# A change to a kernel

A Trainium2 kernel in raw Bass. Each change is traced through the code before it is run; then its result is given, and at the end why.

## The inputs

From the reference program:

~~~python
kernel_name = 'mk_macaron_d1_jaxref_r8_1a96ea'
~~~

The reference program's inputs, by name, type and shape:

~~~text
L0_attn_x: float32 [2, 1024, 128]
L0_attn_W_dkv: float32 [128, 32]
L0_attn_W_uk: float32 [32, 512]
L0_attn_W_uv: float32 [32, 512]
L0_attn_W_dq: float32 [128, 64]
L0_attn_W_uq: float32 [64, 512]
L0_attn_W_qr: float32 [64, 256]
L0_attn_W_kr: float32 [128, 32]
L0_attn_W_out: float32 [512, 128]
L0_attn_idx_wq: float32 [128, 256]
L0_attn_idx_wk: float32 [128, 64]
L0_attn_idx_w: float32 [4]
L0_attn_raw_delta: float32 [16]
L0_ffn_w_qkv: float32 [128, 384]
L0_ffn_w_o: float32 [128, 128]
L0_ffn_g1: float32 [128]
L0_ffn_b1: float32 [128]
L0_ffn_wg: float32 [128, 8]
L0_ffn_w1: float32 [8, 128, 512]
L0_ffn_bb1: float32 [8, 512]
L0_ffn_w2: float32 [8, 512, 128]
L0_ffn_bb2: float32 [8, 128]
L0_ffn_g2: float32 [128]
L0_ffn_b2: float32 [128]
~~~

## The kernel

This version passes the check below. Parts that the changes do not touch are left out, as marked.

~~~python
from contextlib import ExitStack
import numpy as np
import concourse.bass as bass
from concourse import mybir
F32 = mybir.dt.float32
BF16 = mybir.dt.bfloat16
F32R = mybir.dt.float32r
U32 = mybir.dt.uint32
F16 = mybir.dt.float16
ALU = mybir.AluOpType
ACT = mybir.ActivationFunctionType
AX_X = mybir.AxisListType.X
P = 128
B, L, D = 2, 1024, 128
TOK = B * L
NT = TOK // P
TB = L // P
BANK = 512
NG = TOK // BANK
H, HD = 16, 8
PAIRS = B * H // 2
# ... lines 22 to 25 left out
PARTS = 2
STRIP = 32
VW = HD + 1
TILE = 64
PRODS = PARTS * PARTS * HD
MAXROWS = 3
ROWS = PRODS + MAXROWS
RING = 4
# ... lines 34 to 38 left out
BT = 16
NB = B * L // BT
GB = BT // 4
PHASES = B * TB // 2
# ... lines 43 to 51 left out
def far_tile(q):
    return q // 4 * TB + 4 + q % 4
def near_tile(q):
    return q // 4 * TB + 3 - q % 4
# ... lines 56 to 62 left out
def chunks(tile, k):
    tt = tile % TB
# ... lines 65 to 74 left out
def scores_of(s):
    return tile_of(s) % TB * P + LW
# ... lines 77 to 88 left out
        base = PER * (q - 1) - SHIFT
        steps += [(base - 3, 2 * q, "add0"), (base - 1, 2 * q, "add1")]
        steps += [(base + x // 2, 2 * q, x) for x in range(11)] + [(base + 6, 2 * q, "out")]
        steps += [(base + 6, 2 * q + 1, "add0")]
        steps += [(base + 7 + x // 2, 2 * q + 1, x) for x in range(11)] + [(base + 13, 2 * q + 1, "out")]
    return sorted(steps, key=lambda u: u[0])
ONEHOTS = onehots()
OH_AT = {i: [n for n, u in enumerate(ONEHOTS) if u[0] == i] for i in range(NB)}
INDEX = index_units()
# ... lines 98 to 112 stand in the diff
EARLY = 4
HALFWAY = 5
S_RING = 3
PT_RING = 6
TOTAL = UNITS * PAIRS
def first_block(g, kc):
    return [t >= kc for t in QORDER[4 * g:4 * g + 4]].index(True)
def places(u):
    at, out = 0, []
    for g, kc in PASS2[u]:
# ... lines 123 to 127 left out
def diagonals(u):
    return [at for g, kc, p, at in places(u) if QORDER[4 * g + p] == kc]
CUT = [u for u in range(UNITS) if diagonals(u)]
VSIZE = (2 * TB - 1) * VW + STRIP
# ... lines 132 to 155 left out
def rotations():
    theta = (1.0 / np.float32(10000.0) ** (np.float32(2.0) * np.arange(HALF, dtype=np.float32) / np.float32(DR))).astype(np.float32)
    th = np.tile(theta.astype(np.float64), P // HALF)[:, None]
    t = np.arange(L)
# ... lines 160 to 171 left out
def build(nc, ins, const_ap, rot_ap, mask_ap, out):
    at, width = const_layout()
    ffn = {n[7:]: a for n, a in ins.items() if n.startswith("L0_ffn_")}
    attn = {n[8:]: a for n, a in ins.items() if n.startswith("L0_attn_")}
    q_rows = nc.dram_tensor("q_rows", (PAIRS, 2, PARTS, HD, L), F32, kind="Internal").ap()
    k_rows = nc.dram_tensor("k_rows", (PAIRS, 2, HD, PARTS, L), F32, kind="Internal").ap()
    zero_rows = nc.dram_tensor("zero_rows", (MAXROWS, L), F32, kind="Internal").ap()
    wt_rows = nc.dram_tensor("wt_rows", (E, TOK), F32, kind="Internal").ap()
    kv_rows = nc.dram_tensor("kv_rows", (B * L, ROWG), F32, kind="Internal").ap()
    idx_rows = nc.dram_tensor("idx_rows", (PHASES, P * NSEL), F16, kind="Internal").ap()
    with ExitStack() as ctx:
        def sb(name, shape, dt=F32):
            return ctx.enter_context(nc.sbuf_tensor(name, shape, dt))
        def sem(name):
            return ctx.enter_context(nc.semaphore(name))
        twin = [ctx.enter_context(nc.psum_tensor(f"twin{i}", [P, 2 * BANK], F32)) for i in range(4)]
        bank = [twin[i // 2][:, i % 2 * BANK:(i % 2 + 1) * BANK] for i in range(8)]
# ... lines 189 to 193 left out
        ident_b = sb("ident_b", [P, P], BF16)
        mask_qk = sb("mask_qk_b", [P, 4, P], BF16)
        X = sb("X", [P, NT, D])
        XN = sb("XN", [P, NT, D])
        XT = sb("XT", [P, TOK])
        ATT = sb("ATT", [P, NT, D])
        ACC = ATT[:, :, :].rearrange("p t d -> p (t d)")
        HN = sb("HN", [P, NT, D])
# ... lines 202 to 206 left out
        w_qkv = sb("w_qkv", [P, 3 * D])
        w_o = sb("w_o", [P, D])
        wg = sb("wg", [P, E])
        gains = sb("gains", [P, 4, D])
        gain_col = sb("gain_col", [P, 2])
        bb1 = sb("bb1", [P, E, FC])
        bb2 = sb("bb2", [E, D])
# ... lines 214 to 220 left out
        MO = sb("MO", [P, NH * DC // P, D])
# ... lines 222 to 236 left out
        arena = sb("arena", [P, ARENA // 4])
        views = {}
        def view(part, shape, dt=F32, rows=P):
            n = int(np.prod(shape)) * (2 if dt == BF16 else 4) // 4
            off = views.get(part, 0)
            views[part] = off + n
            assert off + n <= ARENA // 4, (part, off + n)
            if dt == F32R:
                return nc.alloc_sbuf_tensor_at(f"{part}_{off}", [rows] + list(shape), dt, offset=arena_at + 4 * off)
            v = arena[0:rows, off:off + n]
            v = v if dt == F32 else v.bitcast(dt)
            if len(shape) == 1:
                return v
            names = "abcd"[:len(shape)]
            sizes = {x: m for x, m in zip(names, shape)}
            return v.rearrange(f"p ({' '.join(names)}) -> p {' '.join(names)}", **sizes)
        views["experts"] = views.get("ffn", 0)
        qparts = view("ffn", (PARTS, TOK), F32R)
        kparts = view("ffn", (PARTS, TOK), F32R)
        H1 = [view("experts", (FC, BANK)) for i in range(2)]
        H1R = [[view("experts", (FC, BANK), F32R) for part in range(2)] for i in range(2)]
        XR = [view("experts", (TOK,), F32R) for part in range(2)]
        W1R = [[view("experts", (F,), F32R) for part in range(2)] for i in range(2)]
        W2R = [[view("experts", (FC, D), F32R) for part in range(2)] for i in range(2)]
        WT = view("experts", (TOK,), rows=E)
        WB = [view("experts", (TOK,)) for i in range(2)]
        YW = [view("experts", (BANK,)) for i in range(2)]
        VA = view("ffn", (PAIRS, 2, TB, VW))
        QB = [view("ffn", (L,), F32R) for i in range(RING)]
        KB = [view("ffn", (L,), F32R) for i in range(RING)]
        VS = [view("ffn", (VSIZE,)) for i in range(RING)]
        OT = view("ffn", (BANK,))
        PT = [view("ffn", (2, BANK)) for i in range(PT_RING)]
# ... lines 270 to 276 stand in the diff
        W2 = [view("ffn", (FC, D)) for i in range(2)]
        QALL = view("sel", (NH, TOK))
        OA = QALL[0:DC]
        RAW = QALL.rearrange("p h t -> p (h t)")
        ROT = QALL[:, NH // 2:, L:]
        CQ = QALL[0:DCQ, NH // 2:NH // 2 + 2, 0:L]
        KL = view("sel", (B, LW + L))
        KVS = view("sel", (NT, ROWG))
        KV64 = view("sel", (NT, DC))
        views["sel2"] = views["tab"] = views["sel"]
        QT = [view("sel", (L,)) for i in range(2)]
        TAB = [view("tab", (8, P), BF16) for part in range(OHPARTS)]
        views["oax"] = views["sel"]
        QI = view("sel", (2, TOK))
        OAX = view("oax", (NH * DC // P, TOK))
        KI = view("sel", (TOK,))
        RLS = view("sel", (4, BANK))
        RL = [RLS[:, i, :] for i in range(4)]
        MASKF = RLS.rearrange("p a n -> p (a n)")[:, 0:5 * 2 * P]
        SC = [view("sel", (L,)) for i in range(2)]
        T1 = SC[0]
        WOUT = SC[1][:, 0:4 * D].rearrange("p (j d) -> p j d", d=D)
        UQT = SC[1][:, 4 * D:6 * D].rearrange("p (j d) -> p j d", d=DCQ)
        UKT = SC[1][:, 6 * D:7 * D].rearrange("p (j d) -> p j d", d=DC)
        UVT = SC[1][:, 7 * D:8 * D].rearrange("p (j d) -> p j d", d=DC)
        G = [view("sel", (GB, ROWG)) for i in range(GR)]
# ... lines 303 to 305 left out
        MU, QRD, QRL = ([t[:, i * L:(i + 1) * L] for i in range(2)] for t in (ATTf, HNf, XNf))
# ... lines 307 to 312 left out
        IDXB = XT[:, :].bitcast(F16)
# ... lines 314 to 319 left out
        oh = sb("oh", [P, 2, NT, E])
        W8 = sb("W8", [P, NT, E])
        spare = sb("spare", [P, 20])
        x_loaded, const_loaded, w_loaded, bb1_loaded, sel_w_loaded = (sem(n) for n in ("x_loaded", "const_loaded", "w_loaded", "bb1_loaded", "sel_w_loaded"))
        setup_done, filled, masks_ready = sem("setup_done"), sem("filled"), sem("masks_ready")
        var_ready, rstd_ready = sem("var_ready"), sem("rstd_ready")
        xn_ready, h_ready = sem("xn_ready"), sem("h_ready")
        turned, xt_ready = sem("turned"), sem("xt_ready")
        qk_done, high_done, low_done = (sem(n) for n in ("qk_done", "high_done", "low_done"))
        zeroed, zero_stored, cut_done = (sem(n) for n in ("zeroed", "zero_stored", "cut_done"))
# ... lines 330 to 336 stand in the diff
        a_done, gelu_done, y_done, acc_done = (sem(n) for n in ("a_done", "gelu_done", "y_done", "acc_done"))
        xr1_ready, xr2_ready, split_done, hr2_done, sum_ready, sum_turned = (sem(n) for n in ("xr1_ready", "xr2_ready", "split_done", "hr2_done", "sum_ready", "sum_turned"))
        wt_stored = sem("wt_stored")
        wb_loaded = [sem(f"wb_loaded{i}") for i in range(2)]
        ew_loaded = [sem(f"ew_loaded{i}") for i in range(2)]
        x_ready = sem("x_ready")
        stored = sem("stored")
        raw_loaded, uqk_turned, uqk_ready, prep_done, prep_ready = (sem(n) for n in ("raw_loaded", "uqk_turned", "uqk_ready", "prep_done", "prep_ready"))
        delta_loaded, sig_ready, ang_ready, trig_ready = (sem(n) for n in ("delta_loaded", "sig_ready", "ang_ready", "trig_ready"))
        qi_done, qi_ready, ki_done, ki_ready = (sem(n) for n in ("qi_done", "qi_ready", "ki_done", "ki_ready"))
# ... lines 347 to 362 left out
        EXP0, PV0, ATT0, GELU0, Y0, ACC0, MAX0, OTURN0, OT0 = S_RING, len(GROUPS), 2, 4, 2, 2, S_RING, 1, 1
        block = ctx.enter_context(nc.Block())
        w1_d, w2_d = ffn["w1"], ffn["w2"].rearrange("e (c p) d -> e p c d", p=P)
        def sp_rows(sp, c, it, buf):
            g = PAIRS * c
            if not isinstance(it, int) or c:
                sp.wait_ge(pv_done, PV0 + len(GROUPS) * (g + it - RING + 1))
            pair = slice(it, it + 1) if isinstance(it, int) else bass.ds(it, 1)
            for s in range(2):
                r = TILE * s
                q = q_rows[pair, s].rearrange("a r d t -> (a r d) t").unsqueeze(1).broadcast_to([PARTS * HD, PARTS, L])
                k = k_rows[pair, s].rearrange("a d r t -> (a d r) t").unsqueeze(0).broadcast_to([PARTS, PARTS * HD, L])
                sp.dma_start(QB[buf][r:r + PRODS, :].bitcast(F32), q).then_inc(rows_loaded[buf], 16)
                sp.dma_start(KB[buf][r:r + PRODS, :].bitcast(F32), k).then_inc(rows_loaded[buf], 16)
                sp.dma_start(QB[buf][r + PRODS:r + ROWS, :].bitcast(F32), zero_rows).then_inc(rows_loaded[buf], 16)
            if isinstance(it, int):
                sp.wait_ge(va_ready, NG * (c + 1))
# ... lines 380 to 385 stand in the diff
            for r in range(PARTS):
                sp.dma_start(q_rows[pairs, :, r].rearrange("j s d t -> (j s) d t"), qparts[:, r, t].bitcast(F32)).then_inc(rows_spilled[b], 16)
            sp.dma_start(k_rows[pairs].rearrange("j s d r t -> (j s d) r t"), kparts[:, :, t].bitcast(F32)).then_inc(rows_spilled[b], 16)
        def sp_expert(sp, c, e, buf):
            if not isinstance(e, int):
                sp.wait_ge(split_done, E * c + e - 1)
            w1e = w1_d[e] if isinstance(e, int) else w1_d[bass.ds(e, 1)].rearrange("a d f -> (a d) f")
            w2e = w2_d[e] if isinstance(e, int) else w2_d[bass.ds(e, 1)].rearrange("a p c d -> p (a c) d")
            sp.dma_start(W1[buf], w1e).then_inc(ew_loaded[buf], 16)
            sp.dma_start(W2[buf], w2e).then_inc(ew_loaded[buf], 16)
        def sp_weights(sp, c, e, buf):
            if not isinstance(e, int):
                sp.wait_ge(acc_done, ACC0 + NG * E * c + NG * (e - 1))
            row = wt_rows[e:e + 1] if isinstance(e, int) else wt_rows[bass.ds(e, 1)]
            sp.dma_start(WB[buf], row.rearrange("a t -> (a t)").partition_broadcast(P)).then_inc(wb_loaded[buf], 16)
        def sp_ffn(sp, c):
# ... lines 402 to 405 left out
            if c == 0:
                sp.wait_ge(zeroed, 1)
                sp.dma_start(zero_rows, PT[0][0:MAXROWS, :, :].rearrange("p s n -> p (s n)")).then_inc(zero_stored, 16)
            sp_spill(sp, c, 0)
            sp.wait_ge(zero_stored, 16)
            sp.wait_ge(rows_spilled[0], (PARTS + 1) * 16 * (c + 1))
            for k in range(RING):
                if k == 2:
                    sp_spill(sp, c, 1)
# ... lines 415 to 423 stand in the diff
            for e in range(2):
                sp_weights(sp, c, e, e)
            with sp.Fori(1, E // 2) as i:
                for k in range(2):
                    sp_expert(sp, c, i * 2 + k, k)
                    sp_weights(sp, c, i * 2 + k, k)
        def sp_sel_loads(sp):
            sp.wait_ge(w_loaded, 16 * 10)
            for dst, src in ((WKV[:, 0:DR], attn["W_kr"]), (WKV[:, DR:DR + HALF], attn["W_kr"][:, HALF:]),
# ... lines 433 to 439 left out
            sp.dma_start(bb1[:, :, :], ffn["bb1"].rearrange("e (f p) -> p e f", p=P), allow_slow_non_contiguous=True).then_inc(bb1_loaded, 16)
# ... lines 441 to 457 left out
        def sp_sel(sp):
# ... lines 459 to 467 left out
            for b in range(B):
                sp.dma_start(kv_rows[b * L:(b + 1) * L].rearrange("(t p) n -> p t n", p=P),
                             KVS[:, b * TB:(b + 1) * TB, :]).then_inc(kv_stored, 16)
            for b in range(B):
                t = b * TB
                sp.dma_start(KV64[0:LW, t + 1:t + TB, :], KVS[LW:P, t:t + TB - 1, 2 * DR:ROWKV]).then_inc(kv64_loaded, 16)
                sp.dma_start(KV64[LW:P, t:t + TB, :], KVS[0:LW, t:t + TB, 2 * DR:ROWKV]).then_inc(kv64_loaded, 16)
                sp.dma_start(KV64[0:LW, t, :], KVS[0:LW, t, 2 * DR:ROWKV]).then_inc(kv64_loaded, 16)
            sp_near(sp, 0)
            for n in range(2 * B):
# ... lines 478 to 480 left out
                for src, row, ready in ((QT, 2 * DR, qt_ready), (QRD, 0, qr_ready), (QRD, DR, qr_ready), (QRL, 3 * DR, qr_ready)):
                    sp.wait_ge(ready, 2 * (n + 1))
                    for h in range(4):
                        sp.dma_start(QALL[row:row + DC, 4 * g + h, b * L:(b + 1) * L], src[n % 2][h * DC:(h + 1) * DC, :]).then_inc(q_placed[n % 2], 16)
# ... lines 485 to 502 left out
        def pool_ffn(pool, c):
# ... lines 504 to 507 left out
            pool_fill(pool, c)
            pool_maxrows(pool, c, 0)
            for u in range(HALFWAY):
                pool_cut(pool, c, 0, 0, u)
            pool_maxrows(pool, c, 1)
            run_steps(pool, pool_step, c)
            for n in (ln + 1, ln + 2):
                pool_rstd(pool, n)
        def pool_fill(pool, c):
            pool.memset(VA[:, :, :, :, HD:VW], 1.0)
# ... lines 518 to 524 stand in the diff
                pool.memset(KB[buf][:, :].bitcast(F32), 0.0)
                pool.drain()
                for s in range(2):
                    pool.memset(KB[buf][TILE * s + PRODS:TILE * s + ROWS, :].bitcast(F32), 1.0)
# ... lines 529 to 535 stand in the diff
            pool.wait_ge(filled, RING * (c + 1))
            pool.wait_ge(top_ready, top)
            if not isinstance(turned_before, int) or turned_before:
                pool.wait_ge(mt_done, turned_before)
            pool.tensor_scalar(parts[0], rowmax[:, :, :], -1.0, None, ALU.mult)
            pool.tensor_scalar(maxrest[:, :, :], rowmax[:, :, :], -1.0, None, ALU.mult)
            pool.drain()
            pool.tensor_tensor(maxrest[:, :, :], maxrest[:, :, :], parts[0], ALU.subtract)
            pool.drain()
            pool.tensor_copy(parts[1], maxrest[:, :, :])
            pool.drain()
            pool.tensor_tensor(parts[2], maxrest[:, :, :], parts[1], ALU.subtract).then_inc(mb_ready, 1)
        def pool_cut(pool, c, it, buf, u):
            if u not in CUT:
                return
            done = EXP0 + TOTAL * c + UNITS * it + u + 1
            if not isinstance(it, int):
                done = pool.to_reg(done)
            pool.wait_ge(filled, RING * (c + 1))
            pool.wait_ge(exp_done, done)
            p = PT[(UNITS * buf + u) % PT_RING]
# ... lines 557 to 560 left out
        def pool_step(pool, c, b, it, buf, left, visit):
            for u in range(HALFWAY, UNITS):
                pool_cut(pool, c, it, buf, u)
            if left >= 1:
                for u in range(HALFWAY):
                    pool_cut(pool, c, it + 1, (buf + 1) % RING, u)
            if left >= 2:
# ... lines 568 to 602 left out
        def pe_pass1(pe, c, it, buf, u, visit, slot):
            n = PAIRS * c + it
            if u == 0:
                pe.wait_ge(rows_loaded[buf], ROW_LOADS * (PAIRS // RING * c + visit + 1))
            at = 0
            for j, (qt, k0, blocks) in enumerate(PASS1[u]):
                for s in range(2):
                    r = slice(TILE * s, TILE * (s + 1))
                    q = QPLACE[qt]
                    m = pe.matmul(bank[2 * slot + s][:, at * P:(at + blocks) * P], QB[buf][r, q * P:(q + 1) * P],
                                  KB[buf][r, k0 * P:(k0 + blocks) * P], start=(j == 0), stop=True, skip_group_check=True)
                at += blocks
            if PASS1[u][0][0] == PASS1[u][0][1]:
                for s in range(2):
                    m = pe.matmul(bank[2 * slot + s][:, :], ident_b[:, :], mask_qk[:, :, :].rearrange("p a q -> p (a q)"),
                                  start=False, stop=True, skip_group_check=True)
            m.then_inc(s1_done, 1)
        def pe_maxrows(pe, c, it):
# ... lines 621 to 635 stand in the diff
                pe.wait_ge(max_done, MAX0 + TOTAL * c + min(m + UNITS + EARLY - 1, TOTAL))
                pe.wait_ge(exp_done, EXP0 + TOTAL * c + m - S_RING + 1)
            slot = 2 * u % S_RING
            for j, (g, kc, p, at) in enumerate(places(u)):
                for s in range(2):
                    r = slice(TILE * s, TILE * (s + 1))
                    x = pe.matmul(bank[2 * slot + s][:, at * P:(at + 4 - p) * P], KB[buf][r, kc * P:(kc + 1) * P],
                                  QB[buf][r, (4 * g + p) * P:(4 * g + 4) * P], start=(j == 0), stop=True, skip_group_check=True)
            x.then_inc(st_done, 1)
        def pe_next(pe, c, it, buf, m, u, visit):
            pe.wait_ge(exp_done, EXP0 + TOTAL * c + m)
            pe_pass1(pe, c, it, buf, u, visit, (2 * ((u + HALFWAY) % UNITS) + 1) % S_RING)
        def pe_values(pe, c, it, buf, group):
            n = PAIRS * c + it
            if group == 0:
                pe.wait_ge(ot_ready, OT0 + n)
                pe.wait_ge(exp_done, EXP0 + UNITS * n + 2)
            pe.wait_ge(cut_done, len(CUT) * n + len([u for u in CUT if u <= GROUPS[group][-1]]))
            for u in GROUPS[group]:
                for g, kc, p, at in places(u):
                    for s in range(2):
                        r = (2 * s + g) * STRIP
                        v = (s * TB + kc) * VW
                        m = pe.matmul(bank[6][r:r + STRIP, p * P:], VS[buf][:, v:v + STRIP],
                                      PT[(UNITS * buf + u) % PT_RING][:, s, at * P:(at + 4 - p) * P], start=(kc == 0), stop=True,
                                      skip_group_check=True)
            m.then_inc(pv_done, 1)
        def pe_outputs(pe, c, it):
            pe.wait_ge(att_done, ATT0 + PAIRS * c + it)
            pe.wait_ge(ot_ready, OT0 + PAIRS * c + it + 1)
# ... lines 666 to 668 left out
        def pe_step(pe, c, b, it, buf, left, visit):
            two, one = (buf + 2) % RING, (buf + 1) % RING
            for u in range(HALFWAY, UNITS):
                pe_scores(pe, c, it, buf, u, left)
                if left >= 2:
                    pe_next(pe, c, it + 2, two, UNITS * it + u, u - HALFWAY, visit + (buf + 2) // RING)
                if u == HALFWAY:
                    pe_values(pe, c, it, buf, 1)
                if u == HALFWAY + 1 and left >= 1:
                    pe_maxrows(pe, c, it + 1)
                if u == HALFWAY + 2:
                    pe_values(pe, c, it, buf, 2)
                if u == HALFWAY + 3:
                    pe_values(pe, c, it, buf, 3)
            if left == 0:
# ... lines 684 to 686 left out
            for u in range(HALFWAY):
                pe_scores(pe, c, it + 1, one, u, left)
                if left >= 2:
                    pe_next(pe, c, it + 2, two, UNITS * (it + 1) + u, u + EARLY, visit + (buf + 2) // RING)
# ... lines 691 to 693 left out
                    pe_outputs(pe, c, it)
                if u == 4:
                    pe_values(pe, c, it + 1, one, 0)
        def pe_ffn(pe, c):
            n_turn = (0, 4)[c]
            pe_turn(pe, lambda t: XN[:, t, :], n_turn, xn_ready, NG * 2 * c)
            for n in range(8):
                b, k = n // 4, n % 4
                if k == 0:
# ... lines 703 to 714 stand in the diff
                                  w_qkv[:, 2 * D:3 * D], start=True, stop=True)
                m.then_inc(v_done, 1)
            pe.wait_ge(masks_ready, 1)
            pe.wait_ge(va_ready, NG * (c + 1))
            pe.wait_ge(low_done, 8 * (c + 1))
            for x in range(UNITS + EARLY):
                pe.wait_ge(max_done, MAX0 + TOTAL * c + x - S_RING + 1)
                pe_pass1(pe, c, x // UNITS, x // UNITS, x % UNITS, 0, (2 * x + 2) % S_RING)
            pe_maxrows(pe, c, 0)
            for u in range(HALFWAY):
                pe_scores(pe, c, 0, 0, u, PAIRS)
# ... lines 726 to 728 left out
            pe.wait_ge(att_done, ATT0 + PAIRS * (c + 1))
            for gq in range(NG):
                for t in range(4):
                    tile = 4 * gq + t
                    m = pe.transpose(bank[gq][:, t * P:(t + 1) * P], ATT[:, tile // TB * TB + QPLACE[tile % TB], :], ident)
                m.then_inc(turned, 1)
            for gq in range(NG):
                pe.wait_ge(xt_ready, NG * (n_turn + 1) + gq + 1)
                for t in range(4):
                    m = pe.matmul(bank[4 + gq][:, t * P:(t + 1) * P], XT[:, (4 * gq + t) * P:(4 * gq + t + 1) * P],
# ... lines 739 to 742 left out
            for t in range(NT):
                m = pe.matmul(bank[4][:, t * E:(t + 1) * E], XT[:, t * P:(t + 1) * P], wg[:, :], start=True, stop=True)
# ... lines 745 to 767 left out
        def run_steps(eng, step, c):
            per = PAIRS // B // RING
            for b in range(B):
                n = per - (b == B - 1)
                with eng.Fori(0, n) as i:
                    for k in range(RING):
                        step(eng, c, b, i * RING + b * (PAIRS // B) + k, k, PAIRS, i + b * per)
            for k in range(RING):
                step(eng, c, B - 1, PAIRS - RING + k, k, RING - 1 - k, B * per - 1)
# ... lines 777 to 798 left out
        def pe_sel(pe):
# ... lines 800 to 812 left out
            for h in range(NH):
                r, j = slice((h % 2) * DH, (h % 2 + 1) * DH), h // 2
                m = pe.matmul(bank[4][h % 4 * DC:(h % 4 + 1) * DC, h // 4 * D:(h // 4 + 1) * D], UVT[r, j, :], WOUT[r, j, :],
# ... lines 816 to 820 left out
            for n in range(8):
                pe.matmul(bank[n][:, :], WIQ[:, (n % 2) * P:(n % 2 + 1) * P], XT[:, (n // 2) * BANK:(n // 2 + 1) * BANK],
                          start=True, stop=True).then_inc(qi_done, 1)
            for n in range(4):
                pe.wait_ge(qi_ready, n + 1)
                pe.matmul(bank[n][:, :], WIK[:, :], XT[:, n * BANK:(n + 1) * BANK], start=True, stop=True).then_inc(ki_done, 1)
            for q in range(4):
                pe.wait_ge(qi_ready, 5 + q)
                for t in range(4):
                    m = pe.matmul(bank[4 + q][:, t * P:t * P + ROWKV], XT[:, (4 * q + t) * P:(4 * q + t + 1) * P], WKV[:, :],
# ... lines 831 to 836 left out
            for n in range(4):
                if n >= 2:
                    pe.wait_ge(kv_ready, n - 1)
                pe.matmul(bank[2 + n][0:ROWKV, :], WKV[:, :], XT[:, n * BANK:(n + 1) * BANK], start=True, stop=True).then_inc(kt_done, 1)
            for n in range(4):
# ... lines 842 to 845 left out
                pe.matmul(bank[6 + n % 2][0:DCQ, :], WDQ[:, :], XT[:, n * BANK:(n + 1) * BANK], start=True, stop=True).then_inc(cq_done, 1)
# ... lines 847 to 883 left out
            for gq in range(NG):
                if gq % (NG // B) == 0:
                    pe.wait_ge(oa_moved[gq // (NG // B)], 16 * NH * TB)
# ... lines 887 to 902 left out
        def pe_index(pe, unit):
            _, s, half, h = unit
# ... lines 905 to 913 left out
            b = tile // TB
            r = slice((h % 2) * DH, (h % 2 + 1) * DH)
            lo, hi = half * BANK, min(scores_of(s), (half + 1) * BANK)
            pe.matmul(o[:, 0:hi - lo], QI[r, h // 2, tile * P:(tile + 1) * P], KI[r, b * L + lo:b * L + hi],
                      start=True, stop=True).then_inc(ix_done, 1)
        def pe_keys(pe, x):
# ... lines 920 to 928 left out
            else:
                b, n = tile // TB, chunks(tile, k)
# ... lines 931 to 936 left out
        def pe_scored(pe, x):
# ... lines 938 to 941 left out
            b, w0 = tile // TB, tile % TB * P + (LW if k >= 4 else 0)
# ... lines 943 to 946 left out
            for g in range(GB):
                pe.matmul(o[g * STRIP:(g + 1) * STRIP, P:2 * P], qs[:, g * STRIP:(g + 1) * STRIP],
                          GTS[x % 3][:, g * P:(g + 1) * P], start=False, stop=True, skip_group_check=True)
            v = 4 if tile % TB == 0 and k < 4 else k % 4
            pe.matmul(o[:, 0:2 * P], ident_b[:, :], maskb[:, v, :], start=False, stop=True, skip_group_check=True).then_inc(s_done, 1)
# ... lines 952 to 963 left out
        def pe_mixed(pe, x):
# ... lines 965 to 972 left out
            for g in range(GB):
                rows = G[(8 * q + k) % GR][:, g, 2 * DR:ROWKV] if far else pts[:, 2 * P + g * DC:2 * P + (g + 1) * DC]
                m = pe.matmul(o[:, g * STRIP:(g + 1) * STRIP], rows, pts[:, P + g * STRIP:P + (g + 1) * STRIP],
                              start=False, stop=True, skip_group_check=True)
            m.then_inc(ob_done, 1)
        def act_turn(act, n, gain=None, bias=None):
            for g in range(NG):
                act.wait_ge(turned, NG * n + g + 1)
                dst = XT[:, g * BANK:(g + 1) * BANK]
                if gain is None:
                    m = act.activation(dst, bank[g][:, :], ACT.Copy)
                else:
                    m = act.activation(dst, bank[g][:, :], ACT.Identity, scale=gain, bias=bias)
                m.then_inc(xt_ready, 1)
        def act_exp(act, c, it, buf, u):
            n = PAIRS * c + it
            act.wait_ge(st_done, UNITS * n + u + 1)
            old = u - PT_RING
# ... lines 991 to 1007 stand in the diff
            act.wait_ge(pv_done, PV0 + len(GROUPS) * (n + 1))
            act.wait_ge(o_turned, OTURN0 + n)
            act.activation(OT[:, :], bank[6][:, :], ACT.Copy).then_inc(ot_ready, 1)
            if left >= 1:
                for u in range(2, HALFWAY):
                    act_exp(act, c, it + 1, one, u)
        def act_ffn(act, c):
            n_turn = (0, 4)[c]
            act_turn(act, n_turn)
            for n in range(8):
                act.wait_ge(qk_done, 8 * c + n + 1)
                b, k = n // 4, n % 4
                t = b * L + k % 2 * BANK
                act.activation((qparts, kparts)[k // 2][:, 0, t:t + BANK], bank[4 + k][:, :], ACT.Copy).then_inc(high_done, 1)
            for g in range(NG):
                act.wait_ge(v_done, NG * c + g + 1)
                b, t0 = 4 * g // TB, 4 * g % TB
                for t in range(4):
# ... lines 1026 to 1033 stand in the diff
            act_turn(act, n_turn + 1)
            act.wait_ge(bb1_loaded, 16)
            act.wait_ge(w_loaded, 16 * 10)
            gain, bias = gain_col[:, 0:1], gain_col[:, 1:2]
            act_turn(act, n_turn + 2, gain, bias)
            for g in range(NG):
                act.activation(XR[0][:, g * BANK:(g + 1) * BANK], bank[g][:, :], ACT.Identity, scale=gain, bias=bias).then_inc(xr1_ready, 1)
            act.wait_ge(lg_ready, c + 1)
            act.activation(lg[:, :, :], lg[:, :, :], ACT.Exp).then_inc(eg_ready, 1)
            for gq in range(NG):
                act.wait_ge(w8_turned, NG * c + gq + 1)
                act.activation(WT[:, gq * BANK:(gq + 1) * BANK], bank[gq][0:E, :], ACT.Copy).then_inc(wt_ready, 1)
            for gq in range(NG):
                act.wait_ge(b2_done, NG * c + gq + 1)
                act.activation(ACC[:, gq * BANK:(gq + 1) * BANK], bank[4 + gq][:, :], ACT.Copy).then_inc(acc0_ready, 1)
            run_experts(act, act_expert, c)
        def act_expert(act, c, e, buf, visit, last):
            act.activation(bias1[buf][:, :], bb1[:, :, :].rearrange("p e f -> p (e f)")[:, bass.ds(e * FC, FC)], ACT.Copy)
# ... lines 1052 to 1068 left out
        def act_sel(act):
# ... lines 1070 to 1072 left out
            act.activation(UQT.rearrange("p a b -> p (a b)"), bank[4][:, 0:NH // 2 * DCQ], ACT.Copy).then_inc(uqk_ready, 1)
            act.activation(UKT.rearrange("p a b -> p (a b)"), bank[5][:, 0:NH // 2 * DC], ACT.Copy).then_inc(uqk_ready, 1)
            act.activation(UVT.rearrange("p a b -> p (a b)"), bank[5][:, NH // 2 * DC:NH * DC], ACT.Copy).then_inc(uqk_ready, 1)
            act.wait_ge(prep_done, 1)
            for k in range(2):
                act.activation(AQ[:, :].rearrange("p (j s c) -> p s j c", s=2, c=DC)[:, k],
                               bank[6 + k][0:DCQ, 0:NH // 2 * DC].rearrange("p (j c) -> p j c", c=DC), ACT.Copy).then_inc(prep_ready, 1)
            act.activation(MO[:, :, :].rearrange("p a d -> p (a d)"), bank[4][:, 0:NH * DC // P * D], ACT.Copy).then_inc(prep_ready, 1)
# ... lines 1081 to 1083 left out
            for n in range(8):
                act.wait_ge(qi_done, n + 1)
                act.activation(QI[:, n % 2, (n // 2) * BANK:(n // 2 + 1) * BANK], bank[n][:, :], ACT.Copy).then_inc(qi_ready, 1)
# ... lines 1087 to 1096 left out
            for n in range(4):
# ... lines 1098 to 1100 left out
                act.activation(KL[2 * DR:ROWKV, b, LW + t:LW + t + BANK], bank[2 + n][2 * DR:ROWKV, :], ACT.Copy).then_inc(kt_c, 1)
            act_log(act, (ATTf[0:2 * DR, :],)).then_inc(kt_log, 1)
            for n in range(4):
                act.wait_ge(cq_done, n + 1)
                act.activation(CQ[:, n // 2, (n % 2) * BANK:(n % 2 + 1) * BANK], bank[6 + n % 2][0:DCQ, :], ACT.Copy).then_inc(cq_ready, 1)
# ... lines 1106 to 1139 left out
        def act_index(act, unit):
            _, s, half, h = unit
# ... lines 1142 to 1144 left out
            if half is None:
                q = s // 2
                src = o[0:NSEL, 0:P].rearrange("p (g t) -> p t g", t=4)
                for t in range(4):
                    m = act.activation(IDX[t * NSEL:(t + 1) * NSEL, q, :], src[:, t, :], ACT.Copy)
# ... lines 1150 to 1152 left out
            r = SCORED.index(v)
# ... lines 1154 to 1160 left out
        def act_queries(act, j):
            _, _, tile, k = place(2 * j)
            t0 = tile * P + k * BT
            if j >= 2:
                act.wait_ge(s_done, 2 * j - 2)
            act.activation(QS[j % 2].rearrange("p (g h t) -> p g h t", h=NH, t=4),
                           QALL[:, :, t0:t0 + 2 * BT].rearrange("p h (g t) -> p g h t", t=4), ACT.Copy).then_inc(qs_ready, 1)
        def act_turned(act, x):
# ... lines 1169 to 1173 left out
            act.activation(PTS[x % 2][:, 0:n], bank[6][:, 0:n], ACT.Copy).then_inc(pts_ready, 1)
# ... lines 1175 to 1183 left out
        def dve_norm(dve, src, dst, n, done):
            for k, h in enumerate(dve_sums(dve, src)):
# ... lines 1186 to 1196 left out
                for t in h:
                    dve.bn_aggr(mv[:, t, :], stats[:, t, :])
                dve.drain()
                dve.tensor_scalar(vareps[:, h[0]:h[-1] + 1], mv[:, h[0]:h[-1] + 1, 1], FFN_EPS, None, ALU.add).then_inc(var_ready, 1)
            return halves
        def dve_max(dve, c, it, u):
            dve.wait_ge(s1_done, UNITS * (PAIRS * c + it) + u + 1)
            slot = (2 * (u + HALFWAY) + 1) % S_RING
            scores = twin[slot][:, :]
# ... lines 1206 to 1221 stand in the diff
            dve.drain()
            if not isinstance(n, int) or n:
                dve.wait_ge(mb_ready, n)
            dve.tensor_reduce(rowmax[:, :, :].rearrange("p s t -> p (s t)"), partial[:, :, :, :].rearrange("p s t j -> p (s t) j"),
                              AX_X, ALU.max).then_inc(top_ready, 1)
            dve.drain()
        def dve_outputs(dve, c, b, it):
            dve.wait_ge(o_turned, OTURN0 + PAIRS * c + it + 1)
            o = bank[7][:, :].rearrange("p (t s h d) -> p s h t d", t=4, s=2, h=2)
# ... lines 1231 to 1233 left out
            att = ATT[:, :, :].rearrange("p t d -> p (t d)")[:, b * L:(b + 1) * L].rearrange("p (h t d) -> p h t d", h=2, d=D)
            for s in range(2):
                m = dve.tensor_tensor(att[:, :, :, bass.ds((it - b * TB) * (2 * HD) + s * HD, HD)], o[:, s, :, :, 0:HD],
                                      rsum[:, s, :, :].unsqueeze(3).broadcast_to([P, 2, 4, HD]), ALU.mult)
            m.then_inc(att_done, 1)
        def dve_step(dve, c, b, it, buf, left, visit):
            if left >= 2:
                for u in range(UNITS):
# ... lines 1242 to 1244 left out
        def dve_split(dve, c, e, buf, visit):
            dve.wait_ge(ew_loaded[buf], 32 * (E // 2 * c + 1 + visit))
            for w, parts in ((W1[buf], W1R[buf]), (W2[buf], W2R[buf])):
                dve.tensor_scalar(parts[0][...], w, 1.0, None, ALU.mult)
            dve.drain()
            for w, parts in ((W1[buf], W1R[buf]), (W2[buf], W2R[buf])):
                m = dve.tensor_tensor(parts[1][...], w, parts[0][...].bitcast(F32), ALU.subtract)
# ... lines 1252 to 1272 left out
        def dve_ffn(dve, c):
            ln = (0, 4)[c]
            dve_norm(dve, X, XN, ln, xn_ready)
            if c == 0:
                dve.wait_ge(const_loaded, 16)
                dve.tensor_copy(ident_b[:, :], ident)
                dve.tensor_copy(mask_qk[:, :, :], cst("mask_qk").unsqueeze(1).broadcast_to([P, 4, P])).then_inc(masks_ready, 1)
            for n in range(8):
                b, k = n // 4, n % 4
                t = slice(b * L + k % 2 * BANK, b * L + (k % 2 + 1) * BANK)
# ... lines 1283 to 1285 left out
            dve.memset(partial[:, :, :, :], -3.0e38)
            dve.drain()
            dve.wait_ge(filled, RING * c + 1)
            for it in range(2):
                for u in range(UNITS):
# ... lines 1291 to 1294 left out
            for gq in range(NG):
                dve.wait_ge(o_done, NG * c + gq + 1)
                dve.tensor_tensor(XN[:, 4 * gq:4 * gq + 4, :], XN[:, 4 * gq:4 * gq + 4, :],
                                  bank[4 + gq][:, :].rearrange("p (t d) -> p t d", d=D), ALU.add)
# ... lines 1299 to 1304 left out
            for g in range(NG):
                t = slice(4 * g, 4 * g + 4)
                dve.tensor_tensor(X[:, t, :], X[:, t, :], gains[:, 3, :].unsqueeze(1).broadcast_to([P, 4, D]), ALU.add)
            for g in range(NG):
                t = slice(g * BANK, (g + 1) * BANK)
                dve.wait_ge(xr1_ready, NG * c + g + 1)
                dve.tensor_tensor(XR[1][:, t], XT[:, t], XR[0][:, t].bitcast(F32), ALU.subtract).then_inc(xr2_ready, 1)
# ... lines 1312 to 1346 left out
            for k, op in ((0, ALU.mult), (1, ALU.add)):
                dve.drain()
                for g in range(NG):
                    dve.tensor_tensor(HN[:, 4 * g:4 * g + 4, :], HN[:, 4 * g:4 * g + 4, :],
                                      gains[:, k, :].unsqueeze(1).broadcast_to([P, 4, D]), op)
            run_experts(dve, dve_expert, c)
            dve.drain()
            for gq in range(NG):
                s = slice(4 * gq, 4 * gq + 4)
                dve.wait_ge(sum_turned, NG * c + gq + 1)
                dve.tensor_tensor(HN[:, s, :], HN[:, s, :], bank[gq][:, :].rearrange("p (t d) -> p t d", d=D), ALU.add)
# ... lines 1358 to 1361 left out
            for k, h in enumerate(halves):
# ... lines 1363 to 1368 left out
        def dve_sel(dve):
# ... lines 1370 to 1456 left out
            for b in range(B):
                dve.tensor_copy(TAB[0][:, 4 * b:4 * b + 4, :], KVS[:, TB * b:TB * b + 4, :])
            dve.drain()
            for b in range(B):
                dve.tensor_tensor(REST[:, 4 * b:4 * b + 4, :], KVS[:, TB * b:TB * b + 4, :], TAB[0][:, 4 * b:4 * b + 4, :], ALU.subtract)
# ... lines 1462 to 1490 left out
            for gq in range(NG):
                dve.wait_ge(mix_done, gq + 1)
                m = dve.tensor_tensor(X[:, 4 * gq:4 * gq + 4, :], X[:, 4 * gq:4 * gq + 4, :],
                                      bank[gq][:, :].rearrange("p (t d) -> p t d", d=D), ALU.add)
            m.then_inc(x_ready, 1)
            dve.drain()
        def dve_select(dve, unit):
            _, s, step = unit
            q, tile, w, sc = s // 2, tile_of(s), scores_of(s), SC[s % 2]
            dve.drain()
            if step in ("add0", "add1"):
# ... lines 1502 to 1504 left out
                for h in range(1, NIH):
                    v = IX_AT[s, half, h]
                    r = SCORED.index(v)
# ... lines 1508 to 1513 left out
            if step == "out":
                f = bidf[:, q % 2, :]
                if s % 2 == 0:
# ... lines 1517 to 1520 left out
                    dve.tensor_scalar(f, f, float(tile // TB * L), None, ALU.add).then_inc(far_ready, 1)
# ... lines 1522 to 1525 left out
                if tile % TB == 0:
# ... lines 1527 to 1541 left out
            elif step % 3 == 1:
# ... lines 1543 to 1545 left out
        def dve_onehot(dve, x):
# ... lines 1547 to 1550 left out
            for c, n in enumerate(OH_AT[x]):
# ... lines 1552 to 1570 left out
        def dve_attended(dve, j):
            dve.wait_ge(ob_done, 4 * j + 4)
            o = bank[7][j % 4 * DC:(j % 4 + 1) * DC, :]
            for pair in range(2):
                _, _, tile, k = place(4 * j + 2 * pair)
                t0 = tile * P + k * BT
                cols = slice(pair * 2 * P, (pair + 1) * 2 * P)
                m = dve.tensor_copy(OA[:, :, t0:t0 + 2 * BT].rearrange("p h (g t) -> p g h t", t=4),
# ... lines 1579 to 1581 left out
        def _(sp):
# ... lines 1583 to 1593 left out
        def _(pool):
# ... lines 1595 to 1601 left out
        def _(pe):
# ... lines 1603 to 1608 left out
        def _(act):
            act.dma_start(const[:, :], const_ap).then_inc(const_loaded, 16)
            for dst, src in ((w_qkv[:, :], ffn["w_qkv"]), (w_o[:, :], ffn["w_o"]), (wg[:, :], ffn["wg"]),
                             (gains[:, 0, :], ffn["g1"].partition_broadcast(P)), (gains[:, 1, :], ffn["b1"].partition_broadcast(P)),
                             (gains[:, 2, :], ffn["g2"].partition_broadcast(P)), (gains[:, 3, :], ffn["b2"].partition_broadcast(P)),
                             (gain_col[:, 0:1], ffn["g1"].rearrange("(p a) -> p a", a=1)),
                             (gain_col[:, 1:2], ffn["b1"].rearrange("(p a) -> p a", a=1)), (bb2[:, :], ffn["bb2"])):
                act.dma_start(dst, src).then_inc(w_loaded, 16)
            act.wait_ge(setup_done, 1)
            act.activation(spare[:, 1:2], spare[:, 0:1], ACT.Copy).then_inc(exp_done, EXP0)
            act.activation(spare[:, 2:3], spare[:, 0:1], ACT.Copy).then_inc(gelu_done, GELU0)
# ... lines 1620 to 1623 left out
        def _(dve):
# ... lines 1625 to 1630 left out
            dve.memset(spare[:, 9:10], 0.0).then_inc(max_done, MAX0)
# ... lines 1632 to 1639 left out
def kernel(**inputs):
# ... lines 1641 to 1651 left out
    out = nc.dram_tensor("out_x", (B, L, D), F32, kind="ExternalOutput").ap()
# ... lines 1653 to 1661 left out
~~~

## The check

Each version is built for the chip and then run in the instruction-level simulator with its race detector on. The run must end, and the outputs must be finite and agree with the reference within bounds. A version can fail by a data race, a semaphore race, a deadlock, NaN or inf, wrong values, a read of memory that it has not written, or a refusal by the build. The simulator fills memory that was never written with NaN and refuses most reads of bytes that still belong to an earlier tile. The race detector takes semaphore waits and drains, with what follows from them, as order. Queue order serves between TensorE's matmuls and transposes, except in the row-tile case below; on another engine it does not order a compute instruction's write after an earlier compute instruction's read, whatever the distance. It also counts as data races, when nothing orders them, two engines on one PSUM bank and 32-partition quadrant, reads included; two matmuls from different row tiles of one tiling mode into one bank and quadrant; and two Pool instructions in which different Q7 cores both read or both write the same 16 partitions, the cores being counted from each operand's start partition. A wait on an engine's compute instruction covers its earlier compute instructions. Most reads of SBUF or PSUM bytes last written under another tensor's name are refused, padding included.

## Change 1, to the kernel above

~~~diff
--- before.py
+++ after.py
@@ -98,15 +98,13 @@
 IX_AT = {u[1:]: v for v, u in enumerate(INDEX)}
 SCORED = [v for v, u in enumerate(INDEX) if u[2] is not None]
 STEPS = select_steps()
-QORDER = [0, 3, 4, 7, 1, 2, 5, 6]
+QORDER = [1, 3, 4, 6, 0, 2, 5, 7]
 QPLACE = [QORDER.index(t) for t in range(TB)]
-MORDER = [0, 2, 3, 1, 4, 6, 7, 5]
-MPLACE = [MORDER.index(t) for t in range(TB)]
 MSLOTS = 5
-PASS1 = [[(4, 0, 4)], [(5, 0, 4)], [(6, 0, 4)], [(7, 0, 4)], [(3, 0, 3), (1, 0, 1)], [(7, 4, 3), (5, 4, 1)], [(2, 0, 2), (6, 4, 2)],
-         [(t, t, 1) for t in MORDER[:4]], [(t, t, 1) for t in MORDER[4:]]]
-PASS2 = [[(0, 0)], [(1, 0)], [(1, 1)], [(0, 1), (0, 7)], [(0, 2), (0, 5)], [(1, 2), (1, 6)], [(0, 3), (0, 6)], [(1, 3), (1, 5)],
-         [(0, 4), (1, 4)]]
+PASS1 = [[(4, 0, 4)], [(5, 0, 4)], [(6, 0, 4)], [(7, 0, 4)], [(1, 0, 1), (3, 0, 3)], [(5, 4, 1), (7, 4, 3)], [(6, 4, 2), (2, 0, 2)],
+         [(t, t, 1) for t in QORDER[:4]], [(t, t, 1) for t in QORDER[4:]]]
+PASS2 = [[(0, 0)], [(1, 0)], [(0, 1)], [(1, 1), (1, 6)], [(1, 2), (1, 7)], [(0, 2), (0, 5)], [(0, 3), (0, 6)], [(1, 3), (1, 4)],
+         [(0, 4), (1, 5)]]
 UNITS = len(PASS1)
 GROUPS = [(0, 1), (2, 3), (4, 5), (6, 7), (8,)]
 GROUP_OF = [g for u in range(UNITS) for g, us in enumerate(GROUPS) if u in us]
@@ -270,7 +268,8 @@
         partial = view("ffn", (2, TB, MSLOTS))
         rowmax = view("ffn", (2, TB))
         maxrest = view("ffn", (2, TB))
-        MB = view("ffn", (TB, P), BF16)
+        MB = view("ffn", (P,), BF16)
+        MT = view("ffn", (P,))
         rsum = view("ffn", (2, 2, 4))
         views["ffn"] = max(views["ffn"], views["experts"])
         W1 = [view("ffn", (F,)) for i in range(2)]
@@ -330,7 +329,7 @@
         v_done, va_ready = sem("v_done"), sem("va_ready")
         rows_spilled = [sem(f"rows_spilled{b}") for b in range(B)]
         rows_loaded = [sem(f"rows_loaded{i}") for i in range(RING)]
-        s1_done, max_done, top_ready, mb_ready, mt_done, maxrow_ready = (sem(n) for n in ("s1_done", "max_done", "top_ready", "mb_ready", "mt_done", "maxrow_ready"))
+        s1_done, max_done, top_ready, mb_ready, mt_done, mt_ready, maxrow_loaded = (sem(n) for n in ("s1_done", "max_done", "top_ready", "mb_ready", "mt_done", "mt_ready", "maxrow_loaded"))
         st_done, exp_done, pv_done, ot_ready, o_turned, att_done = (sem(n) for n in ("st_done", "exp_done", "pv_done", "ot_ready", "o_turned", "att_done"))
         o_done, gate_done, lg_ready, eg_ready, w8_ready = (sem(n) for n in ("o_done", "gate_done", "lg_ready", "eg_ready", "w8_ready"))
         w8_turned, wt_ready, b2_done, acc0_ready = (sem(n) for n in ("w8_turned", "wt_ready", "b2_done", "acc0_ready"))
@@ -380,6 +379,12 @@
             va = VA[:, :, :, :, :].rearrange("p a s k d -> p (a s k d)")
             n = 2 * TB * VW
             sp.dma_start(VS[buf][:, 0:n], va[:, bass.ds(it * n, n)]).then_inc(rows_loaded[buf], 16)
+        def sp_maxrows(sp, c, it, buf):
+            sp.wait_ge(mt_ready, PAIRS * c + it + 1)
+            for s in range(2):
+                r, j = TILE * s + PRODS, s * MAXROWS * TB
+                sp.dma_start(QB[buf][r:r + MAXROWS, :].bitcast(F32).rearrange("r (t q) -> r t q", q=P),
+                             MT[j:j + MAXROWS * TB, :]).then_inc(maxrow_loaded, 16)
         def sp_spill(sp, c, b):
             sp.wait_ge(low_done, 8 * c + 8 // B * (b + 1))
             pairs, t = slice(b * (PAIRS // B), (b + 1) * (PAIRS // B)), slice(b * L, (b + 1) * L)
@@ -415,9 +420,13 @@
                 sp.wait_ge(filled, RING * c + k + 1)
                 sp_rows(sp, c, k, k)
             sp.wait_ge(rows_spilled[1], (PARTS + 1) * 16 * (c + 1))
+            sp_maxrows(sp, c, 0, 0)
             with sp.Fori(1, PAIRS // RING) as i:
                 for k in range(RING):
+                    sp_maxrows(sp, c, i * RING + k - (RING - 1), (k + 1) % RING)
                     sp_rows(sp, c, i * RING + k, k)
+            for it in range(PAIRS - RING + 1, PAIRS):
+                sp_maxrows(sp, c, it, it % RING)
             sp.wait_ge(wt_ready, NG * (c + 1))
             sp.dma_start(wt_rows, WT).then_inc(wt_stored, 16)
             sp.wait_ge(wt_stored, 16 * (c + 1))
@@ -518,7 +527,7 @@
             if c == 0:
                 pool.memset(PT[0][0:MAXROWS, :, :], 0.0).then_inc(zeroed, 1)
             pool.wait_ge(xn_ready, NG * (2 * c + 1))
-            pool.memset(MB[:, :, :].bitcast(F32), 0.0)
+            pool.memset(MB.bitcast(F32), 0.0)
             for buf in range(RING):
                 pool.memset(VS[buf][:, 2 * TB * VW:], 0.0)
                 pool.memset(QB[buf][:, :].bitcast(F32), 0.0)
@@ -529,7 +538,7 @@
                 pool.drain()
                 pool.memset(spare[:, 3:4], float(c)).then_inc(filled, 1)
         def pool_maxrows(pool, c, it):
-            parts = [MB[:, :, 0:2 * STRIP].rearrange("p t (s r) -> p s t r", s=2)[:, :, :, r] for r in range(MAXROWS)]
+            parts = [MB[:, 0:2 * MAXROWS * TB].rearrange("p (s r t) -> p s r t", s=2, r=MAXROWS)[:, :, r, :] for r in range(MAXROWS)]
             top, turned_before = PAIRS * c + it + 1, PAIRS * c + it
             if not isinstance(it, int):
                 top, turned_before = pool.to_reg(top), pool.to_reg(turned_before)
@@ -621,15 +630,12 @@
             n = PAIRS * c + it
             pe.wait_ge(att_done, ATT0 + n - 1)
             pe.wait_ge(mb_ready, n + 1)
-            mt = bank[7][:, :].bitcast(BF16)
-            for p, qt in enumerate(QORDER):
-                m = pe.transpose(mt[:, p * P:(p + 1) * P], MB[:, MPLACE[qt], :], ident_b[:, :])
-            m.then_inc(mt_done, 1)
+            pe.transpose(bank[7][:, :].bitcast(BF16)[:, 0:P], MB, ident_b[:, :]).then_inc(mt_done, 1)
         def pe_scores(pe, c, it, buf, u, left):
             n = PAIRS * c + it
             m = UNITS * it + u
             if u == 0:
-                pe.wait_ge(maxrow_ready, 2 * n + 2)
+                pe.wait_ge(maxrow_loaded, 32 * n + 32)
             if left >= 2:
                 pe.wait_ge(max_done, MAX0 + TOTAL * c + m + UNITS + EARLY - 1)
             else:
@@ -703,12 +709,14 @@
                     pe.wait_ge(xt_ready, NG * n_turn + NG // B * (b + 1))
                 if n >= 4:
                     pe.wait_ge(low_done, 8 * c + n - 3)
-                x = XT[:, b * L:(b + 1) * L]
+                x = XT[:, b * L:(b + 1) * L].rearrange("p (t q) -> p t q", q=P)
                 if k < 2:
-                    x = x.rearrange("p (j i q) -> p j i q", j=2, q=P)[:, :, k:4 - k:3 - 2 * k, :]
+                    for j in range(2):
+                        t0, t1 = QORDER[4 * k + 2 * j:4 * k + 2 * j + 2]
+                        m = pe.matmul(bank[4 + k][:, 2 * j * P:2 * (j + 1) * P], w_qkv[:, 0:D], x[:, t0:t1 + 1:t1 - t0, :], start=True, stop=True)
                 else:
-                    x = x[:, (k - 2) * BANK:(k - 1) * BANK]
-                pe.matmul(bank[4 + k][:, :], w_qkv[:, (k // 2) * D:(k // 2 + 1) * D], x, start=True, stop=True).then_inc(qk_done, 1)
+                    m = pe.matmul(bank[4 + k][:, :], w_qkv[:, D:2 * D], x[:, 4 * (k - 2):4 * (k - 1), :], start=True, stop=True)
+                m.then_inc(qk_done, 1)
             for g in range(NG):
                 for t in range(4):
                     m = pe.matmul(bank[g][:, t * P:(t + 1) * P], XT[:, (4 * g + t) * P:(4 * g + t + 1) * P],
@@ -991,17 +999,19 @@
             act.wait_ge(pv_done, PV0 + len(GROUPS) * (n if old >= 0 else n - 1) + GROUP_OF[old % UNITS] + 1)
             act.activation(PT[(UNITS * buf + u) % PT_RING].rearrange("p s n -> p (s n)"), twin[2 * u % S_RING][:, :], ACT.Exp,
                            scale=float(HD) ** -0.5).then_inc(exp_done, 1)
-        def act_maxrow(act, c, it, buf, s):
-            act.wait_ge(mt_done, PAIRS * c + it + 1)
-            act.activation(QB[buf][TILE * s + PRODS:TILE * s + ROWS, :], bank[7][:, :].bitcast(BF16)[s * STRIP:s * STRIP + MAXROWS, :],
-                           ACT.Copy).then_inc(maxrow_ready, 1)
+        def act_maxrow(act, c, it):
+            n = PAIRS * c + it
+            act.wait_ge(mt_done, n + 1)
+            if not isinstance(n, int) or n:
+                act.wait_ge(maxrow_loaded, 32 * n)
+            act.activation(MT[0:2 * MAXROWS * TB, :], bank[7][:, :].bitcast(BF16)[0:2 * MAXROWS * TB, 0:P], ACT.Copy).then_inc(mt_ready, 1)
         def act_step(act, c, b, it, buf, left, visit):
             n = PAIRS * c + it
             one = (buf + 1) % RING
             for u in range(HALFWAY, UNITS):
                 act_exp(act, c, it, buf, u)
-                if left >= 1 and u - HALFWAY - 1 in (0, 1):
-                    act_maxrow(act, c, it + 1, one, u - HALFWAY - 1)
+                if left >= 1 and u == HALFWAY + 1:
+                    act_maxrow(act, c, it + 1)
             if left >= 1:
                 for u in range(2):
                     act_exp(act, c, it + 1, one, u)
@@ -1026,8 +1036,7 @@
                     dst = VA[:, b * (PAIRS // B):(b + 1) * (PAIRS // B), :, t0 + t, 0:HD].rearrange("p a s d -> p (a s) d")
                     m = act.activation(dst, bank[g][:, t * P:(t + 1) * P].rearrange("p (h d) -> p h d", d=HD), ACT.Copy)
                 m.then_inc(va_ready, 1)
-            for s in range(2):
-                act_maxrow(act, c, 0, 0, s)
+            act_maxrow(act, c, 0)
             for u in range(HALFWAY):
                 act_exp(act, c, 0, 0, u)
             run_steps(act, act_step, c)
@@ -1206,16 +1215,17 @@
             flat = partial[:, :, :, :].rearrange("p s t j -> p s (t j)")
             if len(PASS1[u]) == 1:
                 qt = PASS1[u][0][0]
-                to = flat[:, :, MSLOTS * MPLACE[qt] + (2 if qt == 5 else 0)]
+                to = flat[:, :, MSLOTS * QPLACE[qt] + (4 if qt == 7 else 0)]
                 dve.tensor_reduce(to, scores.rearrange("p (s k) -> p s k", s=2), AX_X, ALU.max).then_inc(max_done, 1)
                 return
-            t0 = MPLACE[PASS1[u][0][0]]
+            (qt, _, n), *others = PASS1[u]
+            p = QPLACE[qt]
             if len(PASS1[u]) == 4:
-                to = partial[:, :, t0:t0 + 4, 1]
-            elif PASS1[u][0][2] == 3:
-                to = flat[:, :, MSLOTS * t0 + 2:MSLOTS * t0 + 6]
+                to = partial[:, :, p:p + 4, 3]
+            elif n == 1:
+                to = flat[:, :, MSLOTS * p + 4:MSLOTS * p + 8]
             else:
-                to = partial[:, :, t0::4, 2]
+                to = partial[:, :, p:p + 3:2, 1]
             dve.tensor_reduce(to, scores.rearrange("p (s t k) -> p s t k", s=2, t=to.shape[2]), AX_X, ALU.max).then_inc(max_done, 1)
         def dve_maxrows(dve, c, it):
             n = PAIRS * c + it
~~~

### Trace

1. Hunks in order.
- Tables: QORDER and QPLACE change, MORDER and MPLACE go, PASS1 is reordered and PASS2 changes. CUT, places() and diagonals() follow from them.
- Views: MB shrinks to 128 bf16 columns; MT (128 fp32) is new.
- Semaphores: maxrow_ready goes; mt_ready and maxrow_loaded come.
- SP: sp_maxrows copies MT to QB rows 32..34 and 96..98, two DMAs per pair; sp_ffn calls it at the start, in the loop and for the last three pairs.
- Pool: the MB memset and the parts layout.
- PE: one transpose into bank 7, a wait on maxrow_loaded, q projections as two matmuls each.
- ACT: act_maxrow writes MT once per pair.
- DVE: dve_max destinations in partial.

2. Projection. QORDER pairs are (1,3), (4,6), (0,2), (5,7). `x[:, t0:t1+1:t1 - t0, :]` gives 1:4:2, 4:7:2, 0:3:2, 5:8:2, which are exactly those tiles. Both matmuls use start=True on disjoint columns of one bank; clearing bits leaves data alone, and nothing accumulates there. Correct.

3. PASS1 and partial. Keys per query tile: 1 has 0; 3 has 0-2; 4 has 0-3; 5 has 0-3 and 4; 6 has 0-3 and 4-5; 7 has 0-3 and 4-6; 2 has 0-1; plus diagonals. Complete.
QPLACE is 1→0, 3→1, 4→2, 6→3, 0→4, 2→5, 5→6, 7→7.
Unit 4 writes flat 4:8: place 0 slot 4 and place 1 slots 0-2. Unit 5 writes 34:38: place 6 slot 4 and place 7 slots 0-2. Unit 3 writes place 7 slot 4. Unit 6 writes places 3 and 5, slot 1, matching (6,...),(2,...). Diagonals take slot 3. No slot is shared, and unused ones hold -3.0e38.

4. Max rows. MB columns are s*24 + r*8 + t, 48 in all, so the transpose puts them on partitions 0..47. `MT[j:j + MAXROWS * TB, :]` with j = 0 or 24 gives 24 rows of 128, the same element order as 3 x 8 x 128 in QB. The t order is places, as QB's columns are. ACT writes MT before mt_ready; the DMA waits on it. PSUM is read by ACT, which is legal.

5. Can maxrow_loaded be met by mixed increments? For pair n, ACT waits `maxrow_loaded, 32 * n` before writing MT, and SP issues pair n only after mt_ready n+1. Both DMAs of pair n-1 have therefore landed first. PE waits 32n+32, both full. Clean, and this also orders MT reuse.

6. Does SP block itself? In trip i=1, k=0, it needs mt_ready for pair 1, then pv_done for pair 0. PE issues the transpose of pair 1 at u=6 of step 0, before pair 0's last values, and needs only pair 2's rows by then, loaded in the prologue. The same offsets hold later; the tail handles pairs 13, 14, 15. No cycle. The zero-row DMA into QB precedes through rows_loaded, s1_done, top_ready, mb_ready, mt_done and mt_ready.

7. PASS2. Group 0 is [1,3,4,6], group 1 is [0,2,5,7]. Widths per unit: 4, 4, 4, 3+1, 3+1, 3+1, 3+1, 2+2, 2+2. Group 0 gets kc 0-6 and group 1 kc 0-7; kc 0 comes first for each, so `start=(kc == 0)` clears each quadrant once, first.

8. CUT now. Unit 0: place 0 holds tile 1, not 0: none. Unit 1: tile 0. Unit 2: tile 1. Unit 3: (1,1) starts at tile 2, (1,6) at tile 7: none. Unit 4: tiles 2 and 7. Unit 5: (0,2) at tile 3, (0,5) at tile 6: none. Unit 6: tiles 3 and 6. Unit 7: (1,3) and (1,4) at tile 5: none. Unit 8: tiles 4 and 5. So CUT = [1, 2, 4, 6, 8]; before it was [0, 2, 3, 5, 6, 7, 8]. The lines computing the cut itself are left out.

9. Who orders PE's reads of PT after ACT's Exp? In pe_values only group 0 has `pe.wait_ge(exp_done, EXP0 + UNITS * n + 2)`. Other groups wait only on cut_done. Formerly each group's last unit (3, 5, 7) was in CUT, and pool_cut waits exp_done for it, so cut_done carried the order. Now units 3, 5 and 7 are uncut: group 1's wait reaches the Exp of unit 2, group 2's unit 4, group 3's unit 6.

10. Does another wait close it? With left >= 2, pe_next waits `exp_done, EXP0 + TOTAL * c + m` before the values: at u=5 units 0..4, at u=7 units 0..6, at u=8 units 0..7. All three are covered in the steady loop.

11. With left = 1 (pair 14) there is no pe_next. Group 1: the preceding left=2 step ran pe_next at m = 9*14+4, covering units 0..3, so unit 3 is ordered. Group 2 at u=7: pe_scores waits exp_done for m - S_RING + 1 = m - 2 units, so units 0..4 of the pair. cut_done gives unit 4. Unit 5 is uncovered. Group 3 at u=8: pe_scores covers 0..5, cut_done 0..6; unit 7 is uncovered.

12. With left = 0 (pair 15), group 1 at u=5: pe_scores covers 140 - 2 = 138 units, pair units 0..2; the cut covers 2. PE reads PT of unit 3, `PT[(UNITS * buf + u) % PT_RING]`, without order after its Exp. Groups 2 and 3 repeat step 11.

13. Could other waits imply it? max_done is DVE work on scores and waits on no later Exp. pe_maxrows in the left=1 step waits on att_done and on mb_ready for pair 15; Pool computed that in the previous step. Pair 15's ot_ready for pair 14 follows only Exp units 0 and 1 of pair 15. Nothing printed reaches units 3, 5 or 7. TensorE and ScalarE run independently, so only a semaphore could order them.

14. Bank 7: pe_outputs writes it after pe_scores(it+1, 0) waited on maxrow_loaded, which follows ACT's read. That place is sound. Views grow by little (MT in, MB much smaller).

15. Weighing: the tables and the DMA route trace correctly. The lost Exp-before-values order in the last two pairs of each pass is independent of data, and a detector going by waits should report PE's read of PT against ACT's write. Stale values would be a secondary effect. The forecast is a data race.

Verdict before the run: it fails with a data race (chance of passing: 6 in 100).

### Result

The version failed with a data race.

~~~text
RaceCondition: Single-core race (core 0)
READ(arena) without proper synchronization with prior op WRITE(arena) which is Activation instruction #202, but this READ is only synchronized with Activation instructions through #201.
Prior Instruction I-13056 : ACT Activation wait:S[pv_done]>=75 out=[dt.float32@arena_set+24988:[[36992, 128], [1, 1024]]] in=[dt.float32@twin1_set:[[1024, 128], [1, 1024]], 0, 0.3535533905932738, 0] func=ActivationFunctionType.Exp  update:S[exp_done]++1
Current Instruction I-4583 :  PE Matmult out=[dt.float32@twin3_set+128:[[1024, 32], [1, 384]]] in=[dt.float32@arena_set+24988:[[36992, 128], [1, 384]], dt.float32@arena_set+19040:[[36992, 128], [1, 32]]] start_tensor_calc=False stop_tensor_calc=True tile_size=(128, 32) tile_position=(0, 0) 
~~~

## Trying a fix

Step 11 found it. `pv_done` >= 75 is PV0 + 5*13 + 5: the Exp of unit 5, pair 14. The Matmult's offset 128 and width 384 are place (0, 2) of that unit, read in group 2. The repair needs an `exp_done` wait through each group's last unit.

~~~diff
--- before.py
+++ after.py
@@ -656,5 +656,5 @@
             if group == 0:
                 pe.wait_ge(ot_ready, OT0 + n)
-                pe.wait_ge(exp_done, EXP0 + UNITS * n + 2)
+            pe.wait_ge(exp_done, EXP0 + UNITS * n + GROUPS[group][-1] + 1)
             pe.wait_ge(cut_done, len(CUT) * n + len([u for u in CUT if u <= GROUPS[group][-1]]))
             for u in GROUPS[group]:
~~~

Every group now waits for the Exp of its own last unit, so units 3, 5 and 7 are covered for every `left`; group 0 keeps its old count of 2. Scores of units 3, 5 and 7 are issued before groups 1, 2 and 3, and their Exps need only earlier `pv_done` and `mt_done` counts, so no cycle arises. What remains is a fault hidden behind this race in the new max-row route or left-out lines; that risk looks small. Chance of passing: 86 in 100.

The patched version passed the check.

The pass confirms that waiting through each group's last unit closes the race; it does not test units 3, 5 and 7 separately, and the patched version was not run on a chip. It cures the fault and keeps the change. Group 4's new wait repeats what `cut_done` gives for unit 8. The forecast's "need only earlier `pv_done` and `mt_done` counts" is false: `act_exp` also waits on `st_done`, `act_maxrow` on `maxrow_loaded`.

## Why change 1 failed

The rule is that engines have their own instruction streams and synchronize only through semaphores (the Trainium skill, architecture page). Before the change, `cut_done` carried the Exp order, since `pool_cut` waits for the Exp and units 3, 5 and 7 were in CUT.

On a chip. PE could be harmed too, since it may read an unfinished PT. This was not run.

The trace in hindsight. The forecast before the run was right. Steps 8, 9 and 11 decided it, and they hold: the recount of CUT, the lost Exp order, and the case left = 1 without `pe_next`.

Step 13 relied partly on a left-out line for when Pool computes the maxima of pair 15. The message settles that doubt for unit 5, since PE was ordered only through #201. The patched version supports the closures on partial, MT and `maxrow_loaded` in the simulator. The unordered reads of units 3 and 7 were not reported separately; the repair's wait covers them as well. Step 14's "Views grow by little" is false, without bearing on the result: per partition MB shrinks from 512 to 64 words of 4 bytes and MT adds 128, so these views shrink by 320 words.

To carry over. When a change to a work table alters which units get an extra stage (here CUT), check every consumer that waits only on that stage's semaphore, and recount the cover in the last iterations, where look-ahead waits such as those in `pe_next` drop out.
